# A change to a kernel

A Trainium2 kernel in raw Bass. Each change is traced through the code before it is run; then its result is given, and at the end why.

## The inputs

The reference program's inputs, by name, type and shape:

~~~text
x: float32 [12500, 128]
src: int32 [200000]
dst: int32 [200000]
edge_attr_4: float32 [200000, 4]
edge_weight: float32 [200000]
node_vec1: float32 [12500, 1]
L0_gnn_sc_ws: float32 [32, 32]
L0_gnn_sc_wv: float32 [32, 32]
L0_gnn_lin1_ws: float32 [32, 32]
L0_gnn_lin1_wv: float32 [32, 32]
L0_gnn_fc_w1: float32 [8, 64]
L0_gnn_fc_w2: float32 [64, 64]
L0_gnn_fc_w3: float32 [64, 128]
L0_gnn_lin2_ws: float32 [64, 32]
L0_gnn_lin2_wv: float32 [64, 32]
L0_gnn_alpha_w: float32 [64, 1]
~~~

## The kernel

This version passes the check below. Parts that the changes do not touch are left out, as marked.

~~~python
from contextlib import ExitStack
from dataclasses import dataclass
import numpy as np
import concourse.bass as bass
from concourse import mybir
F32 = mybir.dt.float32
I32 = mybir.dt.int32
ALU = mybir.AluOpType
ACT = mybir.ActivationFunctionType
AX_X = mybir.AxisListType.X
P = 128
NODES, DIM = 12500, 128
EDGES = 200000
MUL, RBF, HID = 32, 8, 64
CUTOFF = 6.0
EPS = 1e-5
TILES = 6
GROUP = TILES * P
SLOTS = 4
QUAD = SLOTS * GROUP
ITERS = EDGES // QUAD
assert EDGES - ITERS * QUAD <= GROUP
SEGS = 16
SEG = QUAD // SEGS
UNIT = 2 * SEG
UNITS = QUAD // (2 * UNIT)
EDGES_PAD = (ITERS + 2) * QUAD
GROUPS = (ITERS + 1) * SLOTS
OFFSET = [u * GROUP for u in range(SLOTS)]
PAIRS = TILES // 2
META = 5 * TILES
HALVES = 2
NEAR = P // HALVES
HALF_GROUP = GROUP // HALVES
assert HALF_GROUP == UNIT == PAIRS * P
NO_NODE = 1 << 20
RING = 3
NBLK = -(-NODES // P)
NB = 4
STEPS = NBLK // NB
REST = NBLK - STEPS * NB
REST_ROWS = [min(P, NODES - (STEPS * NB + j) * P) for j in range(REST)]
MSG = 8 * MUL
assert REST == 2 and NB == 4
assert STEPS % RING == 0 and (ITERS - 2 - STEPS) % RING == 0 and NB == 2 * REST
COUNT, COLS = MSG, MSG + 1
ALPHA, L2 = 0, 1 + DIM
EARLY = 22
EARLY0 = 42
PLAIN = EARLY0 - 3 - STEPS
TAIL = NBLK - EARLY * NB
PAIR = 2
assert EARLY0 % RING == 0 and PLAIN % RING == 0 and (EARLY - 1) % RING == 0
assert EARLY0 + EARLY == ITERS - 1 and TAIL == 2 * NB + REST
LAST_ROWS = 112
assert PAIRS * LAST_ROWS >= EDGES - ITERS * QUAD and EDGES - ITERS * QUAD <= HALF_GROUP
WINDOW_STEPS = (9, 14, 19)
WIDEST_STEP = 20
SPAN = 4 * CUTOFF
TINY = 2e-5 / SPAN
FAR = 65536.0 / SPAN
ROUND = 1.5 * 2 ** 23
TURN = float(np.nextafter(np.float32(2 * np.pi), np.float32(0)))
@dataclass(frozen=True)
class Turn:
    i: object
    phase: int
    full: object
    def ahead(self, k):
        steps = self.phase + k
        return Turn(self.i + k, steps % RING, self.full + steps // RING)
def turn_of(i):
    return Turn(i, i % RING, i // RING)
def turn_in(t, first, k):
    start = turn_of(first)
    return Turn(RING * t + first, start.phase, t + start.full).ahead(k)
def at_least(eng, sem, value):
    if not isinstance(value, int) or value > 0:
        eng.wait_ge(sem, value)
def gnn_kernel(nc, x, src, dst, sh, dist, node_vec, sc_ws, sc_wv, lin1_ws, lin1_wv,
               fc_w1, fc_w2, fc_w3, lin2_ws, lin2_wv, alpha_w, out):
    lin_table = nc.dram_tensor("lin_table", [NODES, DIM], F32, kind="Internal").ap()
    near_table = nc.dram_tensor("near_table", [GROUPS * P], F32, kind="Internal").ap()
    skip_table = nc.dram_tensor("skip_table", [NODES, DIM], F32, kind="Internal").ap()
    key_table = nc.dram_tensor("key_table", [GROUPS * GROUP], F32, kind="Internal").ap()
    def node_rows(table, step):
        return table[bass.ds(step * (NB * P), NB * P), :].rearrange("(b p) d -> p b d", p=P)
    def rest_rows(table, j):
        lo = (STEPS * NB + j) * P
        return table[lo:lo + REST_ROWS[j], :]
    def group_blocks():
        return [(b, min(P, GROUPS - b * P)) for b in range(-(-GROUPS // P))]
    GB = len(group_blocks())
    def padded(b):
        return (b * P + group_blocks()[b][1]) * GROUP > EDGES
    def window_steps(b):
        return sum(8 if padded(k) else 7 for k in range(b))
    def blocks(n):
        return NB if n < STEPS else REST
    def edges(i):
        return bass.ds(i * QUAD, QUAD)
    def src_rows(i):
        return src[edges(i)].rearrange("(u h p j) -> p (u h) j", u=SLOTS, h=HALVES, j=PAIRS)
    def by_halves(ap):
        return ap.rearrange("p u (h j) -> p (u h) j", h=HALVES)
    with ExitStack() as top:
        def sb(name, shape, dt=F32, ctx=top):
            return ctx.enter_context(nc.sbuf_tensor(name, shape, dt))
        agg = sb("agg", [P, (NBLK + 1) * COLS])
        ident = sb("ident", [P, P])
        iota1 = sb("iota1", [P, P])
        w1 = sb("w1", [P, SEGS // 2, P])
        w2 = sb("w2", [P, P])
        w3 = sb("w3", [P, 2, P])
        w_sc = sb("w_sc", [P, DIM])
        w_lin2 = sb("w_lin2", [P, 2, L2])
        row_scale = sb("row_scale", [P, NBLK])
        minus_mean = sb("minus_mean", [P, NBLK])
        per_turn = sb("per_turn", [P, 1])
        attr_lin2 = sb("attr_lin2", [P, NBLK])
# ... lines 121 to 134 left out
        src_ix = sb("src_ix", [P, RING, SLOTS, TILES], I32)
# ... lines 136 to 138 left out
        with ExitStack() as st:
            def s1(name, shape, dt=F32):
                return sb(name, shape, dt, st)
            def sem(name):
                return st.enter_context(nc.semaphore(name))
# ... lines 144 to 212 left out
            with nc.Block() as block:
                @block.sync
                def _(sp):
# ... lines 216 to 227 left out
                    def weights():
# ... lines 229 to 231 left out
                        for half in range(2):
                            rows = slice(half * HID, (half + 1) * HID)
                            yield w2[rows, rows], fc_w2
                            yield w3[rows, half, :], fc_w3
# ... lines 236 to 274 left out
                def _(pool):
# ... lines 276 to 300 left out
                def _(act):
# ... lines 302 to 341 left out
                def _(pe):
# ... lines 343 to 381 left out
                def _(dve):
# ... lines 383 to 431 left out
                    def places():
# ... lines 433 to 454 left out
                        first, steps = EARLY0 * SLOTS, EARLY * SLOTS
                        dve.scalar_tensor_tensor(out=short_of[:, 0:steps].rearrange("p (n u) -> p n u", u=SLOTS),
                                                 in0=iota1[0:1, 0:EARLY].unsqueeze(2).to_broadcast([1, EARLY, SLOTS]), scalar=float(NB),
                                                 in1=blk_f[:, first:first + steps].rearrange("p (n u) -> p n u", u=SLOTS),
                                                 op0=ALU.mult, op1=ALU.subtract).then_inc(turns_step, 1)
                        dve.tensor_scalar(short_of[:, steps:], blk_f[:, first + steps:], -1.0, float(EARLY * NB), ALU.mult, ALU.add).then_inc(turns_step, 1)
# ... lines 461 to 470 left out
                    for w in (w_lin1, w_sc_m, w1, w2, w_lin2_m, w3):
# ... lines 472 to 517 left out
                    dve.tensor_scalar(w3[:], w3[:], float(HID ** -0.5), None, ALU.mult).then_inc(const_step, 1)
        passes = nc.values_load(passes_i[0:1, 0:1], min_val=1, max_val=-(-NODES // NEAR) * NBLK + 1)
        with ExitStack() as st:
# ... lines 521 to 529 left out
            harm = s2("harm", [P, RING, SLOTS, 4 * TILES])
            key_of = s2("key_of", [P, RING, SLOTS, TILES])
            near_at_node = s2("near_at_node", [P, RING, SLOTS])
            lin_g = s2("lin_g", [P, SLOTS * TILES, DIM])
# ... lines 534 to 552 left out
            onehot = s2("onehot", [P, SLOTS, TILES, NEAR])
            lin_sh = s2("lin_sh", [P, TILES, 3, MUL])
            dot = s2("dot", [P, 2, TILES, MUL])
            lin_sh0 = s2("lin_sh0", [P, 2, TILES, DIM])
            w_s = s2("w_s", [P, TILES, MUL])
            msg = s2("msg", [P, 2, TILES, MSG + 1])
# ... lines 559 to 570 left out
            ps_w = st.enter_context(nc.psum_tensor("ps_w", [P, 8 * P], F32))
# ... lines 572 to 600 left out
            h1_done, h1_ready, h2_done, h2_ready = sem("h1_done"), sem("h1_ready"), sem("h2_done"), sem("h2_ready")
            w_ready, w_copied, w_read = sem("w_ready"), sem("w_copied"), sem("w_read")
            msg_ready, sums_ready = sem("msg_ready"), sem("sums_ready")
# ... lines 604 to 612 left out
            def w_part(u, i):
                return w_sb[:, u % 2, :].rearrange("p (t w c) -> p t w c", t=TILES, c=MUL)[:, :, i, :]
            def held(i):
                return slice(0, TILES, HALVES) if isinstance(i, int) and i == ITERS else slice(0, TILES)
            def landed(s, u):
                if isinstance(s.i, int) and s.i == ITERS:
                    return 16 * (TILES * ITERS + PAIRS)
                return 16 * (TILES * RING * s.full + TILES * (s.phase + 1))
            def wait_rows(eng, s, u):
                eng.wait_ge(gathered[u], landed(s, u))
            def slot_tiles(s, u):
                return lin_g[:, u * TILES:(u + 1) * TILES]
# ... lines 625 to 630 left out
            def ps_key(u):
                return ps_slot(u)[:, 4 * TILES:]
            def harm_col(t):
                return 4 * (t % HALVES * PAIRS + t // HALVES)
            def sh_vec(u):
                in_psum = ps_slot(u)[:, 0:4 * TILES].rearrange("p (t m) -> p t m", m=4)
                return in_psum[:, :, 1:4].unsqueeze(3).to_broadcast([P, TILES, 3, MUL])
# ... lines 638 to 658 left out
            def spread_m(ap):
                return ap.unsqueeze(2).to_broadcast([P, TILES, 3, MUL])
            assert [s.num for s in sems] == list(range(sems[0].num, sems[0].num + len(sems)))
            with nc.Fori(0, passes):
                nc.sync.sem_clear(range(sems[0].num, sems[0].num + len(sems)))
                nc.all_engine_barrier()
                with nc.Block() as block:
                    @block.sync
                    def _(sp):
# ... lines 668 to 672 left out
                        def load_key(s):
                            sp.dma_start(key_of[:, s.phase], key_table[edges(s.i)].rearrange("(u p t) -> p u t", u=SLOTS, t=TILES)).then_inc(key_in[s.phase], 16)
# ... lines 675 to 700 left out
                        load_dist(turn_of(0))
                        load_rest()
                        load_harm(turn_of(0))
                        load_src(turn_of(1))
                        def store_keys(b):
                            n = group_blocks()[b][1]
                            sp.wait_ge(near_step, NEAR_STEPS[b])
                            sp.dma_start(near_table[b * P * P:(b * P + n) * P].rearrange("(g e) -> g e", e=P), near_key[0:n, b, :]).then_inc(near_out, 16)
                            sp.wait_ge(key_step, KEY_STEPS * (b + 1))
                            sp.dma_start(key_table[b * P * GROUP:(b * P + n) * GROUP].rearrange("(g e) -> g e", e=GROUP),
                                         key_all[0:n, b % 2, :]).then_inc(key_out[b], 16)
                        store_keys(0)
                        sp.wait_ge(near_out, 16)
                        sp.wait_ge(key_out[0], 16)
                        load_key(turn_of(0))
                        load_near(turn_of(0))
                        load_dist(turn_of(1))
                        for b in range(1, GB):
                            store_keys(b)
                        sp.wait_ge(near_out, 16 * GB)
                        for b in range(1, GB):
                            sp.wait_ge(key_out[b], 16)
                        load_key(turn_of(1))
                        load_near(turn_of(1))
                        load_harm(turn_of(1))
                        load_dist(turn_of(2))
                        def body(s, share=False, early=False, store=False):
                            if share and not isinstance(s.i, int):
                                sp.wait_ge(rows_stored, REST_X + 16 * (s.i - 1))
                                load_step(s.i - 1)
                            if early:
                                load_early(s)
                            at_least(sp, msg_ready, s.i * SLOTS)
                            load_src(s.ahead(2))
                            sp.wait_ge(quot_ready, s.i + 1)
                            load_dist(s.ahead(3))
                            load_harm(s.ahead(2))
                            load_key(s.ahead(2))
                            load_near(s.ahead(2))
                            if share:
                                store_skip(s.i)
                            if store:
                                store_early(s.ahead(-1))
                        body(turn_of(0), share=True)
                        with sp.Fori(0, STEPS // RING) as t:
                            for k in range(RING):
                                body(turn_in(t, 1, k), share=True)
                        with sp.Fori(0, PLAIN // RING) as t:
                            for k in range(RING):
                                body(turn_in(t, 1 + STEPS, k))
                        for i in range(1 + STEPS + PLAIN, EARLY0):
                            body(turn_of(i))
                        body(turn_of(EARLY0), early=True)
                        with sp.Fori(0, (EARLY - 1) // RING) as t:
                            for k in range(RING):
                                body(turn_in(t, EARLY0 + 1, k), early=True, store=True)
                        store_early(turn_of(EARLY0 + EARLY - 1))
                        sp.wait_ge(gathered[0], landed(turn_of(ITERS), 0))
                        sp.wait_ge(gathered[SLOTS - 1], landed(turn_of(ITERS - 1), SLOTS - 1))
                        sp.wait_ge(src_in[0], src_loads(turn_of(RING * (ITERS // RING))))
                        load_src(turn_of(0))
                        for c in range(RING):
                            last = turn_of(ITERS - (ITERS - c) % RING)
                            sp.wait_ge(src_in[c], src_loads(last) + (0 if c else 16))
                            sp.wait_ge(key_in[c], loads(last))
                            sp.wait_ge(harm_in[c], loads(last))
                            sp.wait_ge(near_in[c], loads(last))
                            sp.wait_ge(dist_landed[c], loads(turn_of(ITERS + 1 - (ITERS + 1 - c) % RING)))
                        sp.wait_ge(x_landed, REST_X + 16 * STEPS)
                        for c in range(RING):
                            sp.wait_ge(early_in[c], 16 * len(range(c, EARLY, RING)))
                        sp.wait_ge(rows_stored, SKIP_STORES + 16 * EARLY)
                    @block.gpsimd
                    def _(pool):
                        def gather(s, u, first=False):
                            if not first:
                                if u == 0:
                                    pool.wait_ge(src_in[s.phase], src_loads(s))
                                pool.wait_ge(near_ready, s.i * SLOTS + u - SLOTS + 1)
                                pool.nop(nofuse=True)
# ... lines 781 to 792 stand in the diff
                                    bass.IndirectOffsetOnAxis(ap=src_ix[rows, s.phase, u, col:col + 1], axis=0)).then_inc(gathered[u], 16)
                        for b in range(OB):
                            pool.wait_ge(lin_stored[b], 16 * (len(range(b, STEPS, OB)) + (REST if b == STEPS % OB else 0)))
                        for u in range(SLOTS):
                            gather(turn_of(0), u, first=True)
                        with pool.Fori(0, (ITERS - 2) // RING) as t:
                            for k in range(RING):
                                for u in range(SLOTS):
                                    gather(turn_in(t, 1, k), u)
                        for u in range(SLOTS):
                            gather(turn_of(ITERS - 1), u)
                        gather(turn_of(ITERS), 0)
                        for u in range(SLOTS):
                            pool.wait_ge(gathered[u], landed(turn_of(ITERS if u == 0 else ITERS - 1), u))
                        pool.dma_reset()
                    @block.tensor
                    def _(pe):
                        def layer1(i, k):
                            i, k = i + k // UNITS, k % UNITS
                            if k == 0:
                                pe.wait_ge(rbf_ready, i + 1)
                            at_least(pe, h1_ready, i * UNITS + k)
                            rows = slice(k * 4 * RBF, (k + 1) * 4 * RBF)
                            for part in range(2):
                                mm = pe.matmul(ps_h1[:, part * SEG:(part + 1) * SEG], w1[rows, 2 * k + part, :], rbf[rows, :],
                                               start=True, stop=True)
                            mm.then_inc(h1_done, 1)
                        def layer2(i, k, first=False):
                            i, k = i + k // UNITS, k % UNITS
                            if first:
                                pe.wait_ge(h1_ready, k + 1)
                            at_least(pe, h2_ready, i * UNITS + k)
                            pe.matmul(ps_h2[:, 0:UNIT], w2[:], h1[:, k % 2, :], start=True, stop=True).then_inc(h2_done, 1)
                        def layer3(i, u):
                            i, u = i + u // SLOTS, u % SLOTS
                            if isinstance(i, int) and (i == ITERS or (i == 0 and u == 0)):
                                pe.wait_ge(h2_ready, i * UNITS + u + 1)
                            at_least(pe, w_copied, i * SLOTS + u)
                            cols = h2[:, u % 2, :].rearrange("p (c j) -> p j c", j=PAIRS)
# ... lines 832 to 837 stand in the diff
                            if isinstance(i, int) and i == ITERS:
                                pe.wait_ge(near_copied, n)
                            for j in range(PAIRS):
                                for half in range(1 if isinstance(i, int) and i == ITERS else HALVES):
                                    t = j * HALVES + half
                                    mm = pe.matmul(ps_near[half * NEAR:(half + 1) * NEAR, 0:MSG + 1], onehot[:, u, t, :], msg[:, u % 2, t, :],
                                                   start=(j == 0), stop=(j == PAIRS - 1))
                            mm.then_inc(near_ready, 1)
                        def segment_sum(i, u):
                            n = i * SLOTS + u
                            pe.wait_ge(near_copied, n + 1)
                            if not last_group(i):
                                pe.wait_ge(agg_ready, n + 1)
                            pe.matmul(ps_nodes(i), far_hot[:, u, :], near_sums[:, u % 2, :], start=True, stop=True).then_inc(sums_ready, 1)
                        def turn_early(n, k):
                            if isinstance(n, int) and n == 0 and k == 0:
                                pe.wait_ge(skip_ready, STEPS + 1)
                            else:
                                pe.wait_ge(early_kept, early_pairs(n, k))
                            for b in range(PAIR):
                                for c in range(2):
                                    mm = pe.transpose(ps_skip[:, (2 * b + c) * P:(2 * b + c + 1) * P], early_block(n, PAIR * k + b)[:, c * P:(c + 1) * P], ident[:])
                            mm.then_inc(early_turned, 1)
                        def apply_early(n, k):
                            pe.wait_ge(early_copied, early_pairs(n, k) + 1)
                            for b in range(PAIR):
                                for c in range(2):
                                    mm = pe.matmul(ps_early[:, b, :], sumT[:, (2 * b + c) * P:(2 * b + c + 1) * P], w_lin2[:, c, :], start=(c == 0), stop=(c == 1))
                            mm.then_inc(early_done, 1)
                        def turn_rows(i):
                            pe.wait_ge(centered, i + 1)
                            at_least(pe, skip_ready, i)
                            for b, rows in skip_rows(i):
                                mm = pe.transpose(ps_skip[:, b * P:b * P + rows], rows_in[0:rows, b, :], ident[0:rows, 0:rows])
                            mm.then_inc(rows_turned, 1)
                        def skip_layer(i):
                            pe.wait_ge(hT_ready, i + 1)
                            for b, rows in skip_rows(i):
                                mm = pe.matmul(ps_skip[0:rows, b * P:(b + 1) * P], hT_in[:, b * P:b * P + rows], w_sc[:], start=True, stop=True)
                            mm.then_inc(sc_done, 1)
                        layer1(0, 0)
                        layer1(0, 1)
                        layer2(0, 0, first=True)
                        layer1(0, 2)
                        layer2(0, 1, first=True)
                        layer3(0, 0)
                        def body(i, share=False, early=False, finish=False, last=False):
                            for u in range(SLOTS):
                                if share and u == 1:
                                    turn_rows(i)
                                if not last or u + 3 <= SLOTS:
                                    layer1(i, u + 3)
# ... lines 890 to 895 stand in the diff
                                    segment_sum(i - 1, SLOTS - 1)
                                near_layer(i, u)
                                if share and u == 1:
                                    skip_layer(i)
                                if finish and u == 0:
                                    apply_early(i - 1 - EARLY0, 1)
                                if early and u == 1:
                                    turn_early(i - EARLY0, 0)
                                if early and u == 2:
                                    apply_early(i - EARLY0, 0)
                                if early and u == 3:
                                    turn_early(i - EARLY0, 1)
                        body(0, share=True)
                        with pe.Fori(1, STEPS + 1) as i:
                            body(i, share=True)
                        with pe.Fori(STEPS + 1, EARLY0) as i:
                            body(i)
                        for i in range(EARLY0, EARLY0 + EARLY):
                            body(i, early=True, finish=i > EARLY0)
                        body(ITERS - 1, finish=True, last=True)
                        segment_sum(ITERS - 1, SLOTS - 1)
                        near_layer(ITERS, 0)
                        segment_sum(ITERS, 0)
                    @block.scalar
                    def _(act):
                        def distances(s):
                            act.wait_ge(dist_landed[s.phase], loads(s))
                            at_least(act, quot_ready, s.i)
                            act.activation(far[:], dist_in[:, s.phase], ACT.Abs, scale=float(1 / SPAN)).then_inc(far_step, 1)
                        def sines(i):
                            act.wait_ge(frac_ready, i + 1)
                            act.activation(frac[:], frac[:], ACT.Sin, scale=TURN).then_inc(sine_ready, 1)
                            act.wait_ge(sine_ready, i + 1)
                            act.activation(frac[:, 1, :], frac[:, 1, :], ACT.Square).then_inc(square_ready, 1)
                        def silu1(i, k):
                            i, k = i + k // UNITS, k % UNITS
                            act.wait_ge(h1_done, i * UNITS + k + 1)
                            act.activation(h1[:, k % 2, :], ps_h1[:, 0:UNIT], ACT.Silu,
                                           scale=float(RBF ** -0.5)).then_inc(h1_ready, 1)
                        def silu2(i, k):
                            i, k = i + k // UNITS, k % UNITS
                            act.wait_ge(h2_done, i * UNITS + k + 1)
                            act.activation(h2[:, k % 2, :], ps_h2[:, 0:UNIT], ACT.Silu,
                                           scale=float(HID ** -0.5)).then_inc(h2_ready, 1)
                        def scale_lin(s, u):
                            s, u = s.ahead(u // SLOTS), u % SLOTS
                            n = s.i * SLOTS + u
                            wait_rows(act, s, u)
                            if u == 0:
                                act.wait_ge(harm_in[s.phase], loads(s))
                            at_least(act, w_read, n - 1)
                            for j in range(TILES)[held(s.i)]:
                                last = act.activation(lin_sh0[:, u % 2, j, :], slot_tiles(s, u)[:, j, :], ACT.Copy,
                                                      scale=harm[:, s.phase, u, harm_col(j):harm_col(j) + 1])
                            last.then_inc(lin_sh0_ready, 1)
                        def copy_w(i, u):
                            i, u = i + u // SLOTS, u % SLOTS
                            n = i * SLOTS + u
                            act.wait_ge(w_ready, n + 1)
                            at_least(act, w_read, n - 1)
                            act.activation(w_sb[:, u % 2, :], ps_w[:, 0:TILES * P], ACT.Copy).then_inc(w_copied, 1)
                        def copy_near(i, u):
                            n = i * SLOTS + u
                            act.wait_ge(near_ready, n + 1)
                            act.activation(near_sums[:, u % 2, :], ps_near[:, 0:MSG + 1], ACT.Copy).then_inc(near_copied, 1)
                        def center(i):
                            act.wait_ge(x_landed, REST_X + 16 * i)
                            for b, rows in skip_rows(i):
                                last = act.activation(rows_in[0:rows, b, :], x_in[0:rows, b, :], ACT.Relu, bias=minus_mean[0:rows, bass.ds(skip_block(i, b), 1)])
                            last.then_inc(centered, 1)
                        def copy_rows(i):
                            act.wait_ge(rows_turned, i + 1)
                            blk, rows = skip_rows(i)[-1]
                            act.activation(hT_in[:, 0:blk * P + rows], ps_skip[:, 0:blk * P + rows], ACT.Copy).then_inc(hT_ready, 1)
                        def scale_sc(i):
                            act.wait_ge(sc_done, i + 1)
                            for b, rows in skip_rows(i):
                                last = act.activation(ps_skip[0:rows, b * P:(b + 1) * P], ps_skip[0:rows, b * P:(b + 1) * P], ACT.Copy,
                                                      scale=row_scale[0:rows, bass.ds(skip_block(i, b), 1)])
                            last.then_inc(sc_scaled, 1)
# ... lines 976 to 1051 left out
                    def _(dve):
# ... lines 1053 to 1129 left out
                        def products(s, u):
# ... lines 1131 to 1136 left out
                            dve.tensor_copy(ps_slot(u)[:, 0:4 * TILES].rearrange("p (j h m) -> p j h m", j=PAIRS, h=HALVES),
# ... lines 1138 to 1143 left out
                        def columns(s, u):
# ... lines 1145 to 1155 left out
                            dve.tensor_tensor(onehot[:, u, h], iota1[:, 0:NEAR].unsqueeze(1).to_broadcast([P, TILES, NEAR])[:, h],
                                              ps_key(u).unsqueeze(2).to_broadcast([P, TILES, NEAR])[:, h], ALU.is_equal)
# ... lines 1158 to 1213 left out
                        def accumulate(i, u):
# ... lines 1215 to 1217 left out
                            dve.wait_ge(sums_ready, n + 1)
# ... lines 1219 to 1281 left out
        with ExitStack() as st:
            def s3(name, shape, dt=F32):
                return sb(name, shape, dt, st)
            def sem(name):
                return st.enter_context(nc.semaphore(name))
# ... lines 1287 to 1306 left out
            with nc.Block() as block:
                @block.sync
                def _(sp):
# ... lines 1310 to 1320 left out
                def _(pe):
# ... lines 1322 to 1333 left out
                def _(dve):
# ... lines 1335 to 1367 left out
                def _(act):
# ... lines 1369 to 1400 left out
~~~

## The check

Each version is built for the chip and then run in the instruction-level simulator with its race detector on. The run must end, and the outputs must be finite and agree with the reference within bounds. A version can fail by a data race, a semaphore race, a deadlock, NaN or inf, wrong values, a read of memory that it has not written, or a refusal by the build. The simulator fills memory that was never written with NaN and refuses most reads of bytes that still belong to an earlier tile.

## Change 1, to the kernel above

~~~diff
--- before.py
+++ after.py
@@ -781,12 +781,6 @@
                             rows = slice(0, LAST_ROWS if isinstance(s.i, int) and s.i == ITERS else P)
                             tiles = range(TILES)[held(s.i)]
                             for k, t in enumerate(tiles):
-                                if not first and k == 2:
-                                    pool.wait_ge(h2_done, s.i * SLOTS + u)
-                                    pool.nop(nofuse=True)
-                                if not first and k == 4:
-                                    pool.wait_ge(sums_ready, s.i * SLOTS + u - SLOTS + 1)
-                                    pool.nop(nofuse=True)
                                 col = t % HALVES * PAIRS + t // HALVES
                                 pool.indirect_dma_start(
                                     slot_tiles(s, u)[rows, t, :], None, lin_table,
@@ -832,6 +826,9 @@
                             for j in range(PAIRS):
                                 mm = pe.matmul(ps_w[:, 2 * j * P:(2 * j + 2) * P], cols[:, j, :], w3[:], start=True, stop=True)
                             mm.then_inc(w_ready, 1)
+                        def keep_busy(n):
+                            for _ in range(n):
+                                pe.matmul(ps_w[:, TILES * P:], w2[:], w3[:], start=True, stop=True)
                         def near_layer(i, u):
                             n = i * SLOTS + u
                             pe.wait_ge(msg_ready, n + 1)
@@ -890,6 +887,7 @@
                                 if not last or u + 2 <= SLOTS:
                                     layer2(i, u + 2)
                                 layer3(i, u + 1)
+                                keep_busy(2)
                                 if u > 0:
                                     segment_sum(i, u - 1)
                                 elif not isinstance(i, int) or i > 0:
~~~

### Trace

1. The hunks in order.
 - Hunk 1, `gather` on the gpsimd queue: removes two mid-slot waits, `h2_done` at k == 2 and `sums_ready` at k == 4, with their `nop`s.
 - Hunk 2, tensor queue: defines `keep_busy(n)`, matmuls from `w2` and `w3` into `ps_w[:, TILES * P:]`, with no wait and no increment.
 - Hunk 3, `body` on the tensor queue: calls `keep_busy(2)` after every `layer3(i, u + 1)`, ahead of `segment_sum`.

2. Does hunk 1 drop the guard on `lin_g`? Write n = 4i + u. The gather into slot u overwrites the rows of group n - 4. The remaining wait is `near_ready >= n - 3`. At i = 1, u = 0 (n = 4) it asks for 1, so `near_layer(0, 0)` is complete. That layer waited for `msg_ready >= 1`. In the middle, i = 30, u = 2 (n = 122), it asks for 119, so group 118's messages exist. At `gather(turn_of(ITERS), 0)`, i = 65 and n = 260; it asks for 257, covering group 256 in the same slot. A message is made from the gathered rows, so the message's completion stands behind their reads as far as the printed consumers show.

3. Did the removed waits carry anything else? `h2_done >= n` concerns the PE's second layer, whose output `ps_h2` the gather never touches. `sums_ready >= n - 3` concerns `segment_sum` of group n - 4, which reads `far_hot` and `near_sums`, not `lin_g`. The index guard `src_in[s.phase]` stays at u == 0, and `gathered[u]` still gets 16 per tile. The refill by `load_src(s.ahead(2))` at turn i hits phase (i - 1) % 3 after `msg_ready >= 4i`, so turn i - 1's messages exist. These waits paced the queue; hunk 1 closes.

4. Operands of the new matmul. `w2` is [128, 128]. `w3` is [128, 2, 128], so 256 moving columns. The output is columns 768 to 1023 of `ps_w`, also 256 columns. Both weights are already used whole by `layer2` and `layer3`, and reach the PE finished before this section. All 256 output columns lie in one bank: 1024 columns of 4 bytes are 4096 bytes, two banks, and 768 to 1023 sit in the second one (512 to 1023). The shape is legal.

5. Does `start=True` damage the accumulation bits there? The Trainium skill's PSUM page says such a matmul clears bits over the whole bank for the written quadrants, not data. `layer3` with j = 2 writes columns 512 to 767 of this bank, start and stop in one matmul. No sum is open across `keep_busy`, so its data stands.

6. Who else uses the second bank? `copy_w` on ACT does `act.wait_ge(w_ready, n + 1)` and then reads `ps_w[:, 0:TILES * P]`, columns 0 to 767, including 512 to 767. `w_ready` is incremented by the last matmul of `layer3`, which precedes `keep_busy` in program order. For i = 0, u = 0: `layer3(0, 1)` waits `w_copied >= 1`, writes, raises `w_ready` to 2, and the PE goes straight to two matmuls into the second bank. ACT may start the copy for n = 1 at that same value 2.

7. Does any later wait order the two? The next wait on the PE before the dummies is none at all; `segment_sum` and `near_layer` come afterwards. `w_copied >= 2` is asked only by the next `layer3`. At a middle trip, i = 30, u = 1, the same holds: `w_ready` reaches 123, the copy opens, the dummies write with no wait. In the last body, u = 3, `layer3(65, 0)` is followed by the same pair. Addresses are disjoint, but the PSUM page states that a TensorE write and a ScalarE access in one bank and quadrant collide even at disjoint columns. All four quadrants are written and read.

8. A correction to step 7's weight: before the change the bank was covered, since each `layer3` waits `w_copied` and each copy waits `w_ready`. So the overlap is new. `ps_slot`'s placement is in the lines left out; whether it also uses columns 768 onward cannot be said.

9. Weighing. Hunk 1 only removes pacing. Hunk 3 puts unguarded PE writes beside ACT reads in the second bank of `ps_w` in every slot. No printed wait separates them, and the copy becomes ready at just that point. The forecast is a PSUM bank conflict, counted as a data race; the remaining doubt is whether the detector judges by bank or by byte.

Verdict before the run: it fails with a data race (chance of passing: 33 in 100).

### Result

The version failed with a data race.

~~~text
PsumBankConflict: PSUM bank conflict (core 0): Activation READ(ps_w) and the earlier PE WRITE(ps_w) both use PSUM bank 4, partitions 0-31, and nothing orders them: the earlier instruction is PE instruction #222 and engine Activation is only synchronized with PE instructions through #220.
Prior Instruction I-2317 :  PE Matmult out=[dt.float32@ps_w_set+768:[[1024, 128], [1, 256]]] in=[dt.float32@w3_set:[[256, 128], [1, 256]], dt.float32@w2_set:[[128, 128], [1, 128]]] start_tensor_calc=True stop_tensor_calc=True tile_size=(128, 128) tile_position=(0, 0) 
Current Instruction I-5090 : ACT Activation wait:S[w_ready]>=2 out=[dt.float32@key_all_set+768:[[1536, 128], [1, 768]]] in=[dt.float32@ps_w_set:[[1024, 128], [1, 768]], 0, 1, 0] func=ActivationFunctionType.Copy  update:S[w_copied]++1
~~~

## Trying a fix

Steps 6 and 7 found it: PE #222 is a `keep_busy` write at `ps_w+768`; `w_ready` >= 2 orders the copy only through #220. The writes need the `w_copied` wait before them and the `w_ready` increment after; columns 0 to 255 also avoid unseen users of 768 onward.

~~~diff
--- before.py
+++ after.py
@@ -823,4 +823,5 @@
                                 pe.wait_ge(h2_ready, i * UNITS + u + 1)
                             at_least(pe, w_copied, i * SLOTS + u)
+                            keep_busy(2)
                             cols = h2[:, u % 2, :].rearrange("p (c j) -> p j c", j=PAIRS)
                             for j in range(PAIRS):
@@ -829,5 +830,5 @@
                         def keep_busy(n):
                             for _ in range(n):
-                                pe.matmul(ps_w[:, TILES * P:], w2[:], w3[:], start=True, stop=True)
+                                pe.matmul(ps_w[:, 0:2 * P], w2[:], w3[:], start=True, stop=True)
                         def near_layer(i, u):
                             n = i * SLOTS + u
@@ -888,5 +889,4 @@
                                     layer2(i, u + 2)
                                 layer3(i, u + 1)
-                                keep_busy(2)
                                 if u > 0:
                                     segment_sum(i, u - 1)
~~~

Each dummy now follows the `w_copied` wait and precedes the matmul that raises `w_ready`, so both neighbouring copies are ordered against it. The j = 0 matmul overwrites columns 0 to 255 with `start=True`, so values stand. `layer3(0, 0)` gains a pair, with no count changed. The remaining risk is that left-out `far_hot` or PSUM accesses relied on the waits removed from `gather`; a pass is likely. Chance of passing: 80 in 100.

The patched version passed the check.

The run confirms the new placement and shows no further fault; the patched version was not run on a chip. The patch cures the fault. "Each dummy now follows the `w_copied` wait" is false for `layer3(0, 0)`: `at_least` skips a value of 0, and no earlier copy exists in that pass. Given up is the fillers' chance to run beside the copy. Hunk 1 passed together with the patch.

## Why change 1 failed

The deciding rule is by bank and quadrant, not by address; the Trainium skill's PSUM page gives it. Before the change, `at_least(pe, w_copied, i * SLOTS + u)` and `mm.then_inc(w_ready, 1)` enclosed the writes to `ps_w` that `layer3` makes. The changed kernel could be harmed on a chip too, if the two accesses coincide in time: that page says such an overlap raises `PSUM_COLLISION` (status 1004) and colliding reads mostly get wrong data.

The trace in hindsight. Steps 6 and 7 decided it, and they hold; 123 at i = 30, u = 1 recounts correctly. The result settles step 9's doubt: the detector judges by bank, since columns 768 to 1023 and 0 to 767 share no byte. Step 3's closing of the removed waits is supported by the pass, since the patched version does not put them back. Step 8's "each `layer3` waits `w_copied`" is false for `layer3(0, 0)`, for the reason given above; its conclusion that the bank was covered stands. Step 8's doubt over `ps_slot` stays open, because the patched version writes columns 0 to 255 instead. Step 4's claim that the weights are finished before this section rested on left-out lines, and step 2 on the printed consumers alone.

To carry over. When filler matmuls are added into spare PSUM columns, check which bank and quadrants they fall in, and whether every read or write that another engine makes there is ordered against the filler. Here that means issuing the filler after the wait for the previous copy and before the increment that opens the next one.
